# Second half: double-buffered output tile and layer-2 PSUM, single layer-1 PSUM, GELUs issued in pairs

A Trainium2 kernel in raw Bass, reviewed for correctness before it was run.

## The reference

~~~python
import numpy as np
import jax
import jax.numpy as jnp
def _softmax(x, axis=-1):
    return jax.nn.softmax(x, axis=axis)
def _gelu(x):
    return jax.nn.gelu(x, approximate=True)
def _silu(x):
    return jax.nn.silu(x)
def _sigmoid(x):
    return jax.nn.sigmoid(x)
def _layernorm(x, axis=-1, eps=1e-5):
    m = jnp.mean(x, axis=axis, keepdims=True)
    v = jnp.var(x, axis=axis, keepdims=True)
    return (x - m) / jnp.sqrt(v + eps)
def _scatter_add(tgt, idx, src, axis=0):
    return tgt.at[idx].add(src)
def _segment_sum(src, seg, n):
    return jax.ops.segment_sum(src, seg, n)
kernel_name = 'mk_conv_preact_d1_conv_nchw64_947ccc'
def setup_inputs(seed: int = 0):
    np.random.seed(seed)
    _w = jnp.asarray
    def _rec_inputs():
        import jax
        import jax.numpy as jnp
        _gk = jax.random.key(seed)
        x = -0.0003929 + 0.9999 * jax.random.normal(jax.random.fold_in(_gk, 1), (16, 64, 128, 128), jnp.float32)
        return x
    x = _rec_inputs()
    def _L0_conv_setup():
        import jax, jax.numpy as jnp
        import numpy as np
        GRID_SIZE = 5
        SPLINE_ORDER = 3
        MODES = 16
        def make_grid():
            h = 2.0 / GRID_SIZE
            return jnp.arange(-SPLINE_ORDER, GRID_SIZE + SPLINE_ORDER + 1, dtype=jnp.float32) * h - 1.0
        def b_splines(x, grid):
            xe = x[..., None]
            bases = ((xe >= grid[:-1]) & (xe < grid[1:])).astype(x.dtype)
            for k in range(1, SPLINE_ORDER + 1):
                left = (xe - grid[:-(k + 1)]) / (grid[k:-1] - grid[:-(k + 1)])
                right = (grid[k + 1:] - xe) / (grid[k + 1:] - grid[1:-k])
                bases = left * bases[..., :-1] + right * bases[..., 1:]
            return bases
        def kan_linear(x, base_w, spline_w, scaler, grid):
            base = jax.nn.silu(x) @ base_w.T
            b = b_splines(x, grid)
            spline = jnp.einsum('nik,oik->no', b, spline_w * scaler[..., None])
            return base + spline
        def spectral_conv2d(x, w1, w2):
            b, c, h, w = x.shape
            x_ft = jnp.fft.rfft2(x)
            out_ft = jnp.zeros((b, c, h, w // 2 + 1), dtype=jnp.complex64)
            out_ft = out_ft.at[:, :, :MODES, :MODES].set(jnp.einsum('bixy,ioxy->boxy', x_ft[:, :, :MODES, :MODES], w1))
            out_ft = out_ft.at[:, :, -MODES:, :MODES].set(jnp.einsum('bixy,ioxy->boxy', x_ft[:, :, -MODES:, :MODES], w2))
            return jnp.fft.irfft2(out_ft, s=(h, w))
        key = jax.random.key(seed)
        ks = jax.random.split(key, 13)
        c = 64
        sc = 1.0 / c
        inp = {'x': jax.random.normal(ks[0], (16, c, 128, 128), dtype=jnp.float32), 'spec_w1_r': jax.random.normal(ks[1], (c, c, MODES, MODES), dtype=jnp.float32) * sc, 'spec_w1_i': jax.random.normal(ks[2], (c, c, MODES, MODES), dtype=jnp.float32) * sc, 'spec_w2_r': jax.random.normal(ks[3], (c, c, MODES, MODES), dtype=jnp.float32) * sc, 'spec_w2_i': jax.random.normal(ks[4], (c, c, MODES, MODES), dtype=jnp.float32) * sc, 'conv_w': jax.random.normal(ks[5], (c, c), dtype=jnp.float32) * 0.05, 'conv_b': jax.random.normal(ks[6], (c,), dtype=jnp.float32) * 0.05, 'k1_base': jax.random.normal(ks[7], (c, c), dtype=jnp.float32) * 0.05, 'k1_spline': jax.random.normal(ks[8], (c, c, GRID_SIZE + SPLINE_ORDER), dtype=jnp.float32) * 0.05, 'k1_scaler': jax.random.normal(ks[9], (c, c), dtype=jnp.float32) * 0.05 + 1.0, 'k2_base': jax.random.normal(ks[10], (c, c), dtype=jnp.float32) * 0.05, 'k2_spline': jax.random.normal(ks[11], (c, c, GRID_SIZE + SPLINE_ORDER), dtype=jnp.float32) * 0.05, 'k2_scaler': jax.random.normal(ks[12], (c, c), dtype=jnp.float32) * 0.05 + 1.0}
        return inp
    _L0_conv_all = _L0_conv_setup()
    _L0_conv_in = {k: v for k, v in _L0_conv_all.items() if k in ('spec_w1_r', 'spec_w1_i', 'spec_w2_r', 'spec_w2_i', 'conv_w', 'conv_b', 'k1_base', 'k1_spline', 'k1_scaler', 'k2_base', 'k2_spline', 'k2_scaler', )}
    del _L0_conv_all
    return {
        "x": x,
        "L0_conv_spec_w1_r": _L0_conv_in["spec_w1_r"],
        "L0_conv_spec_w1_i": _L0_conv_in["spec_w1_i"],
        "L0_conv_spec_w2_r": _L0_conv_in["spec_w2_r"],
        "L0_conv_spec_w2_i": _L0_conv_in["spec_w2_i"],
        "L0_conv_conv_w": _L0_conv_in["conv_w"],
        "L0_conv_conv_b": _L0_conv_in["conv_b"],
        "L0_conv_k1_base": _L0_conv_in["k1_base"],
        "L0_conv_k1_spline": _L0_conv_in["k1_spline"],
        "L0_conv_k1_scaler": _L0_conv_in["k1_scaler"],
        "L0_conv_k2_base": _L0_conv_in["k2_base"],
        "L0_conv_k2_spline": _L0_conv_in["k2_spline"],
        "L0_conv_k2_scaler": _L0_conv_in["k2_scaler"],
    }
def reference(x, L0_conv_spec_w1_r, L0_conv_spec_w1_i, L0_conv_spec_w2_r, L0_conv_spec_w2_i, L0_conv_conv_w, L0_conv_conv_b, L0_conv_k1_base, L0_conv_k1_spline, L0_conv_k1_scaler, L0_conv_k2_base, L0_conv_k2_spline, L0_conv_k2_scaler):
    import jax
    import jax.numpy as jnp
    def _L0_conv_ref(x, spec_w1_r, spec_w1_i, spec_w2_r, spec_w2_i, conv_w, conv_b, k1_base, k1_spline, k1_scaler, k2_base, k2_spline, k2_scaler):
        import jax, jax.numpy as jnp
        import numpy as np
        GRID_SIZE = 5
        SPLINE_ORDER = 3
        MODES = 16
        def make_grid():
            h = 2.0 / GRID_SIZE
            return jnp.arange(-SPLINE_ORDER, GRID_SIZE + SPLINE_ORDER + 1, dtype=jnp.float32) * h - 1.0
        def b_splines(x, grid):
            xe = x[..., None]
            bases = ((xe >= grid[:-1]) & (xe < grid[1:])).astype(x.dtype)
            for k in range(1, SPLINE_ORDER + 1):
                left = (xe - grid[:-(k + 1)]) / (grid[k:-1] - grid[:-(k + 1)])
                right = (grid[k + 1:] - xe) / (grid[k + 1:] - grid[1:-k])
                bases = left * bases[..., :-1] + right * bases[..., 1:]
            return bases
        def kan_linear(x, base_w, spline_w, scaler, grid):
            base = jax.nn.silu(x) @ base_w.T
            b = b_splines(x, grid)
            spline = jnp.einsum('nik,oik->no', b, spline_w * scaler[..., None])
            return base + spline
        def spectral_conv2d(x, w1, w2):
            b, c, h, w = x.shape
            x_ft = jnp.fft.rfft2(x)
            out_ft = jnp.zeros((b, c, h, w // 2 + 1), dtype=jnp.complex64)
            out_ft = out_ft.at[:, :, :MODES, :MODES].set(jnp.einsum('bixy,ioxy->boxy', x_ft[:, :, :MODES, :MODES], w1))
            out_ft = out_ft.at[:, :, -MODES:, :MODES].set(jnp.einsum('bixy,ioxy->boxy', x_ft[:, :, -MODES:, :MODES], w2))
            return jnp.fft.irfft2(out_ft, s=(h, w))
        grid = make_grid()
        w1 = spec_w1_r + 1j * spec_w1_i
        w2 = spec_w2_r + 1j * spec_w2_i
        x1 = spectral_conv2d(x, w1, w2)
        x2 = jnp.einsum('bchw,oc->bohw', x, conv_w) + conv_b[None, :, None, None]
        y = x1 + x2
        b, c, h, w = y.shape
        y_flat = y.transpose(0, 2, 3, 1).reshape(-1, c)
        y_flat = kan_linear(y_flat, k1_base, k1_spline, k1_scaler, grid)
        y_flat = kan_linear(y_flat, k2_base, k2_spline, k2_scaler, grid)
        y = y_flat.reshape(b, h, w, c).transpose(0, 3, 1, 2)
        return jax.nn.gelu(y, approximate=False)
    def _gn(v, G=32, eps=1e-5):
        B_, C_, H_, W_ = v.shape
        g = v.reshape(B_, G, C_ // G, H_, W_)
        m = jnp.mean(g, axis=(2, 3, 4), keepdims=True)
        s = jnp.var(g, axis=(2, 3, 4), keepdims=True)
        return ((g - m) / jnp.sqrt(s + eps)).reshape(v.shape)
    def _ln_c(v, eps=1e-6):
        m = jnp.mean(v, axis=1, keepdims=True)
        s = jnp.var(v, axis=1, keepdims=True)
        return (v - m) / jnp.sqrt(s + eps)
    def _ln_t(v, eps=1e-5):
        m = jnp.mean(v, axis=-1, keepdims=True)
        s = jnp.var(v, axis=-1, keepdims=True)
        return (v - m) / jnp.sqrt(s + eps)
    def _to_tokens(v):
        B_, C_, H_, W_ = v.shape
        return v.reshape(B_, C_, H_ * W_).transpose(0, 2, 1)
    def _from_tokens(t, like):
        B_, C_, H_, W_ = like.shape
        return t.transpose(0, 2, 1).reshape(B_, C_, H_, W_)
    x = x + _L0_conv_ref(_gn(x), L0_conv_spec_w1_r, L0_conv_spec_w1_i, L0_conv_spec_w2_r, L0_conv_spec_w2_i, L0_conv_conv_w, L0_conv_conv_b, L0_conv_k1_base, L0_conv_k1_spline, L0_conv_k1_scaler, L0_conv_k2_base, L0_conv_k2_spline, L0_conv_k2_scaler)
    return x
_drawn_inputs = setup_inputs
def setup_inputs(seed=0):
    import zlib
    import numpy as np
    out = dict(_drawn_inputs(seed))
    spreads = {}
    factors = {'L0_conv_spec_w1_r': 7.278,
     'L0_conv_spec_w1_i': 7.287,
     'L0_conv_spec_w2_r': 7.275,
     'L0_conv_spec_w2_i': 7.292,
     'L0_conv_conv_b': 2.862,
     'L0_conv_k1_scaler': 8.0,
     'L0_conv_k2_scaler': 8.0}
    for name, (base, spread) in spreads.items():
        noise = np.random.default_rng([zlib.crc32(name.encode()), seed]).standard_normal(out[name].shape)
        drawn = base * np.exp(spread * noise) if base else spread * noise
        out[name] = jnp.asarray(drawn.astype(out[name].dtype))
    for name, factor in factors.items():
        out[name] = (out[name] * factor).astype(out[name].dtype)
    return out
~~~

## The kernel before

This version passed the check below.

Parts that the change does not touch are left out, as marked.

~~~python
from contextlib import ExitStack
import numpy as np
import concourse.bass as bass
from concourse import mybir
F32 = mybir.dt.float32
ALU = mybir.AluOpType
ACT = mybir.ActivationFunctionType
AX = mybir.AxisListType
P = 128
B, C, H, W = 16, 64, 128, 128
G = 32
CG = C // G
MODES = 16
EPS = 1e-5
ORDER, GRID = 3, 5
KNOT = 2.0 / GRID
NB = GRID + ORDER
EDGE = (NB + ORDER) * KNOT / 2
KNOTS = [(k + 0.5) * KNOT for k in range(NB // 2 + 1)]
NK = len(KNOTS)
F_SILU, F_X, F_ABS, F_CUBES, F_SQUARE, F_CUBE = 0, 1, 2, 3, 3 + 2 * NK, 4 + 2 * NK
NF = 5 + 2 * NK
NS = MODES + 1
NU = 2 * MODES + 1
CH_GRP = 8
N_GRP = C // CH_GRP
MIX_ROWS = 8
MIX_BUFS = 3
MIX_CHUNKS = 2 * MODES // MIX_ROWS
S_BANK = 8
PAIRS = B // 2
TN = 1024
TH = TN // W
TILES_PAIR = H * W // TN
TILES = PAIRS * TILES_PAIR
MM = 512
RING = 2
HH = TH // 2
# ... lines 39 to 61 left out
def build(nc, x, w1_r, w1_i, w2_r, w2_i, conv_w, conv_b, k1_base, k1_spline, k1_scaler,
          k2_base, k2_spline, k2_scaler, dft_h, dft_w, inv_h, inv_w, pick, ident, out):
    modes_dram = nc.dram_tensor("modes_scratch", [2 * MODES, 2 * B, MODES * C], F32, kind="Internal").ap()
    rows_dram = nc.dram_tensor("rows_scratch", [B, H, 2 * MODES * C], F32, kind="Internal").ap()
    with ExitStack() as keep:
        def held(name, shape):
            return keep.enter_context(nc.sbuf_tensor(name, shape, F32))
# ... lines 69 to 78 left out
        x_loaded = keep.enter_context(nc.semaphore("x_loaded"))
        rows_loaded = keep.enter_context(nc.semaphore("rows_loaded"))
        inverse_rows(nc, locals())
        second_half(nc, locals())
def first_half(nc, t):
    with ExitStack() as ctx:
        def sb(name, shape):
            return ctx.enter_context(nc.sbuf_tensor(name, shape, F32))
# ... lines 87 to 91 left out
        with ExitStack() as inner:
            t["rs_signed"] = inner.enter_context(nc.sbuf_tensor("rs_signed", [P, 2, B], F32))
            t["mix_w"] = [inner.enter_context(nc.sbuf_tensor(f"mix_w{i}", [P, C, MIX_ROWS, MODES], F32))
                          for i in range(MIX_BUFS)]
            t["modes_doubled"] = [inner.enter_context(nc.semaphore(f"modes_doubled{i}")) for i in range(2)]
            t["mix_loaded"] = [inner.enter_context(nc.semaphore(f"mix_loaded{k}")) for k in range(MIX_CHUNKS)]
            statistics(nc, t)
            mix_modes(nc, t)
def load_mix_part(nc, t, k, part, o0, n_o):
    half, rows = k // (MODES // MIX_ROWS), k % (MODES // MIX_ROWS) * MIX_ROWS
    src = ((t["w1_r"], t["w1_i"]), (t["w2_r"], t["w2_i"]))[half][part]
    nc.sync.dma_start(t["mix_w"][k % MIX_BUFS][part * C:(part + 1) * C, bass.ds(o0, n_o)],
                      src[:, bass.ds(o0, n_o), rows:rows + MIX_ROWS, :]).then_inc(t["mix_loaded"][k], 16)
def place(j):
    if isinstance(j, int):
        return j // TILES_PAIR, j % TILES_PAIR, j % RING, j % 2
    return (j >> 4) & (PAIRS - 1), j & (TILES_PAIR - 1), j & (RING - 1), j & 1
def tile_in_dram(a, pair, k):
    v = a.rearrange("(p i) c (t h) w -> p (i c) t (h w)", i=2, h=TH)
    return v[bass.ds(pair, 1), :, bass.ds(k, 1), :].rearrange("p c t n -> (p c) (t n)")
def load_tile(sp, t, where):
    pair, k, slot, par = where
    x_in = t["x"].rearrange("(p i) c (t n h) w -> p t n c i (h w)", i=2, n=2, h=HH)
# ... lines 115 to 124 left out
def prepare_weights(nc, t):
    conv_two, conv_bias, kan_w, inv_w_sb = t["conv_two"], t["conv_bias"], t["kan_w"], t["inv_w_sb"]
    with ExitStack() as ctx:
        def sb(name, shape):
            return ctx.enter_context(nc.sbuf_tensor(name, shape, F32))
        def sem(name):
            return ctx.enter_context(nc.semaphore(name))
        PAD = ORDER + 1
# ... lines 133 to 142 left out
        turned = [ctx.enter_context(nc.psum_tensor(f"turned{i}", [P, C], F32)) for i in range(2)]
# ... lines 144 to 149 left out
        def _(sp):
# ... lines 151 to 155 left out
            for dst, src in loads:
                sp.dma_start(dst, src).then_inc(natural_loaded, 16)
            for d in range(2):
                sp.dma_start(conv_bias[d * C:(d + 1) * C, :],
# ... lines 160 to 162 left out
            for l in range(2):
                sp.wait_ge(bias_ready, l + 1)
                sp.dma_start(t["kan_b"][l][C:P, :], t["kan_b"][l][0:C, :]).then_inc(consts_loaded, 16)
            sp.wait_ge(consts_loaded, 80)
        n_loads = 1 + 2 * 3 + 2
        @block.vector
        def _(dve):
# ... lines 170 to 177 left out
            for l in range(2):
# ... lines 179 to 222 left out
                nc.vector.tensor_copy(m[:, F_ABS, :], first)
                nc.vector.tensor_reduce(t["kan_b"][l][0:C, :], zero, AX.X, ALU.add).then_inc(bias_ready, 1)
                link(nc.vector.memset(both[l][:], 0.0))
                nc.vector.tensor_copy(mats[l][:, :, 1, :], mats[l][:, :, 0, :]).then_inc(doubled, 1)
# ... lines 227 to 242 left out
def forward(nc, t):
    modes, stats = t["modes"], t["stats"]
    with ExitStack() as ctx:
        def sb(name, shape):
            return ctx.enter_context(nc.sbuf_tensor(name, shape, F32))
        def sem(name):
            return ctx.enter_context(nc.semaphore(name))
        PARTS = 8
        QC = C // PARTS
# ... lines 252 to 255 left out
        along_h = [ctx.enter_context(nc.psum_tensor(f"along_h{i}", [P, CH_GRP, NU], F32)) for i in range(4)]
        along_w = [ctx.enter_context(nc.psum_tensor(f"along_w{i}", [C, S_BANK, 2, 2 * MODES], F32)) for i in range(3)]
# ... lines 258 to 265 left out
        def _(sp):
            def load(par, b):
                for q in range(PARTS):
                    src = t["x"][b].rearrange("c h w -> h c w") if isinstance(b, int) else \
                        t["x"][bass.ds(b, 1)].rearrange("a c h w -> h (a c) w")
                    sp.dma_start(img[:, par, q * QC:(q + 1) * QC, :],
                                 src[:, q * QC:(q + 1) * QC, :]).then_inc(img_loaded[par][q], 16)
            sp.dma_start(dft_h_sb[:], t["dft_h"]).then_inc(tables_loaded, 16)
            sp.dma_start(dft_w_sb[:], t["dft_w"]).then_inc(tables_loaded, 16)
            load(0, 0)
            load(1, 1)
            with sp.Fori(1, B // 2) as b2:
                for par in range(2):
                    sp.wait_ge(modes_kept, 2 * b2 + par)
                    load(par, 2 * b2 + par)
        @block.vector
        def _(dve):
            with dve.Fori(0, B // 2) as b2:
                for par in range(2):
                    b = 2 * b2 + par
                    for q in range(PARTS):
                        dve.wait_ge(img_loaded[par][q], 16 * (b2 + 1))
                        for g in range(q * QC // CG, (q + 1) * QC // CG):
                            ins = nc.vector.bn_stats(stats[:, bass.ds(b, 1), g, :],
# ... lines 290 to 298 left out
        def _(pe):
            pe.sem_inc(modes_kept, 1)
            pe.wait_ge(tables_loaded, 32)
            with pe.Fori(0, B // 2) as b2:
                for par in range(2):
                    b = 2 * b2 + par
                    for g in range(N_GRP):
                        if g % (QC // CH_GRP) == 0:
                            pe.wait_ge(img_loaded[par][g * CH_GRP // QC], 16 * (b2 + 1))
                        pe.wait_ge(freq_ready, N_GRP * b + (g + 1))
                        for c in range(CH_GRP):
# ... lines 310 to 322 left out
        @block.scalar
        def _(act):
            act.sem_inc(freq_ready, 4)
            with act.Fori(0, B // 2) as b2:
                for par in range(2):
                    b = 2 * b2 + par
                    for g in range(N_GRP):
                        act.wait_ge(along_h_done, N_GRP * b + (g + 1))
                        nc.scalar.activation(freq[:, par, :, CH_GRP * g:CH_GRP * (g + 1)],
                                             along_h[g % 4][:].rearrange("p c u -> p u c"),
                                             ACT.Copy).then_inc(freq_ready, 1)
def statistics(nc, t):
    modes, stats = t["modes"], t["stats"]
    conv_two, conv_bias, image_rs, pair_bias = t["conv_two"], t["conv_bias"], t["image_rs"], t["pair_bias"]
    with ExitStack() as ctx:
        def sb(name, shape):
            return ctx.enter_context(nc.sbuf_tensor(name, shape, F32))
        def sem(name):
            return ctx.enter_context(nc.semaphore(name))
# ... lines 342 to 357 left out
        ps_mean = ctx.enter_context(nc.psum_tensor("ps_mean", [P, B, G], F32))
        ps_var = ctx.enter_context(nc.psum_tensor("ps_var", [P, B, G], F32))
        ps_bias = [ctx.enter_context(nc.psum_tensor(f"ps_bias{i}", [P, PAIRS], F32)) for i in range(2)]
# ... lines 361 to 366 left out
        def _(sp):
            sp.dma_start(pick_sb[:], t["pick"]).then_inc(pick_loaded, 16)
            for k, ss in enumerate((slice(0, S_BANK), slice(S_BANK, NS))):
                for part in range(2):
                    src = modes[0:C, ss, :, part * MODES:(part + 1) * MODES, :]
                    dst = modes[C:P, ss, :, (1 - part) * MODES:(2 - part) * MODES, :]
                    sp.dma_start(dst.rearrange("p s g k b -> p (s g) (k b)"),
                                 src.rearrange("p s g k b -> p (s g) (k b)")).then_inc(t["modes_doubled"][k], 16)
                for part in range(2):
                    load_mix_part(nc, t, k, part, 0, C)
# ... lines 377 to 394 left out
        @block.scalar
        def _(act):
            act.wait_ge(var_ready, 1)
            nc.scalar.activation(root[:], var[:], ACT.Sqrt).then_inc(root_ready, 1)
        @block.vector
        def _(dve):
# ... lines 401 to 412 left out
            nc.vector.scalar_tensor_tensor(out=dev_sq[:], in0=dev[:], scalar=float(n_half), in1=dev[:],
                                           op0=ALU.mult, op1=ALU.mult).then_inc(dev_ready, 1)
            def pick_own(k, src, dst):
                link(nc.vector.tensor_tensor(picked[:, k], src[:], pick_sb[:].unsqueeze(1).to_broadcast([P, B, G]),
                                             ALU.mult))
                link(nc.vector.tensor_reduce(dst[:], picked[:, k], AX.X, ALU.add))
            dve.wait_ge(pick_loaded, 16)
            pick_own(0, mean_bg, mean_c)
            dve.wait_ge(var_done, 1)
            pick_own(1, ps_var, var)
            link(nc.vector.tensor_scalar(var[:], var[:], EPS, None, ALU.add))
            dve.sem_inc(var_ready, 1)
            dve.wait_ge(root_ready, 1)
            link(nc.vector.reciprocal(quot[:], root[:]))
            link(nc.vector.tensor_tensor(quot[:], quot[:], var[:], ALU.mult))
            link(nc.vector.tensor_tensor(doubled[:], quot[:], root[:], ALU.add))
            link(nc.vector.tensor_scalar(doubled[:], doubled[:], 0.5, None, ALU.mult))
            link(nc.vector.reciprocal(rs_c[:], doubled[:]))
# ... lines 431 to 437 left out
            for i in range(2):
                rows = slice(i * C, (i + 1) * C)
                link(nc.vector.tensor_scalar(pair_bias[rows, :], ps_bias[i][rows, :], -1.0, conv_bias[rows, 0:1],
                                             ALU.mult, ALU.add))
            for part in range(2):
                link(nc.vector.tensor_copy(t["rs_signed"][:, part, :], rs_c[:]))
            link(nc.vector.tensor_scalar(t["rs_signed"][C:P, 0, :], rs_c[C:P, :], -1.0, None, ALU.mult))
            dve.wait_ge(t["modes_doubled"][0], 32)
            for half in range(2):
                rows = slice(half * C, (half + 1) * C)
                dc = modes[rows, 0, 0, half * MODES, :]
                link(nc.vector.scalar_tensor_tensor(out=dc, in0=mean_c[rows, :], scalar=-float(H * W), in1=dc,
                                                    op0=ALU.mult, op1=ALU.add))
def mix_modes(nc, t):
    modes, modes_dram, rs_signed = t["modes"], t["modes_dram"], t["rs_signed"]
    with ExitStack() as ctx:
        def sb(name, shape):
            return ctx.enter_context(nc.sbuf_tensor(name, shape, F32))
        def sem(name):
            return ctx.enter_context(nc.semaphore(name))
        normed = [sb(f"normed{i}", [P, MODES + 1, 2, B]) for i in range(2)]
        mixed = [sb(f"mixed{i}", [2 * B, MODES * C]) for i in range(2)]
        ps = [ctx.enter_context(nc.psum_tensor(f"mix_ps{i}", [C, 2, MM], F32)) for i in range(2)]
# ... lines 461 to 464 left out
        CHUNK = MIX_ROWS // 2
        @block.vector
        def _(dve):
            nc.vector.memset(normed[0][:, MODES, :, :], 0.0).then_inc(cleared, 1)
            nc.vector.memset(normed[1][:, MODES, :, :], 0.0).then_inc(cleared, 1)
            for quarter in range(4):
# ... lines 471 to 473 left out
                with dve.Fori(0, S_BANK // 2) as x2:
                    for u in range(2):
                        xx = 2 * x2 + (u + x0)
                        s = xx if half == 0 else xx * -1 + MODES
                        dve.wait_ge(mix_done, xx + (MODES * half + 1))
                        nc.vector.tensor_tensor(
                            normed[u][:, 0:MODES, :, :].rearrange("p k r b -> p r k b"),
                            modes[:, bass.ds(s, 1), half, :, :].rearrange("p s (r k) b -> p (s r) k b", r=2),
                            rs_signed[:].unsqueeze(2).to_broadcast([P, 2, MODES, B]),
                            ALU.mult).then_inc(normed_ready, 1)
        @block.tensor
        def _(pe):
            pe.sem_inc(mix_done, 2)
            pe.wait_ge(cleared, 2)
            for k in range(MIX_CHUNKS):
                pe.wait_ge(t["mix_loaded"][k], 32 if k < 2 else 16 * MIX_ROWS)
                with pe.Fori(0, CHUNK) as x2:
                    for u in range(2):
# ... lines 492 to 494 left out
                        for ky in range(MODES):
                            ins = nc.tensor.matmul(
                                ps[u][:, ky // 8, (ky % 8) * C:(ky % 8 + 1) * C],
                                normed[u][:, ky:ky + 2, :, :].rearrange("p k r b -> p (k r b)"),
                                t["mix_w"][k % MIX_BUFS][:, :, bass.ds(row, 1), ky].rearrange("p o x -> p (o x)"),
                                start=True, stop=True)
                        ins.then_inc(mix_done, 1)
        @block.scalar
        def _(act):
            act.sem_inc(mix_kept, 2)
            act.sem_inc(stored[0], 16)
            act.sem_inc(stored[1], 16)
            with act.Fori(0, MODES) as x2:
                for u in range(2):
                    act.wait_ge(mix_done, 2 * x2 + (u + 3))
                    act.wait_ge(stored[u], 16 * (x2 + 1))
                    nc.scalar.activation(mixed[u][:], ps[u][0:2 * B, :, :].rearrange("p a n -> p (a n)"),
                                         ACT.Copy).then_inc(mix_kept, 1)
        @block.sync
        def _(sp):
            for k in range(MIX_CHUNKS):
                if MIX_BUFS <= k + 2 < MIX_CHUNKS:
                    sp.wait_ge(mix_done, MIX_ROWS * k + 2)
                with sp.Fori(0, CHUNK) as x2:
                    for u in range(2):
                        n = 2 * x2 + (u + MIX_ROWS * k)
                        sp.wait_ge(mix_kept, n + 3)
                        sp.dma_start(modes_dram[bass.ds(n, 1)].rearrange("a q f -> (a q) f"),
                                     mixed[u][:]).then_inc(stored[u], 16)
                        if k + 2 < MIX_CHUNKS:
# ... lines 525 to 527 left out
def inverse_rows(nc, t):
    modes_dram, rows_dram = t["modes_dram"], t["rows_dram"]
    with ExitStack() as ctx:
        def sb(name, shape):
            return ctx.enter_context(nc.sbuf_tensor(name, shape, F32))
        def sem(name):
            return ctx.enter_context(nc.semaphore(name))
        K = 4 * MODES
        BANKS = 2 * MODES * C // MM
# ... lines 537 to 539 left out
        ps = [[ctx.enter_context(nc.psum_tensor(f"rows_ps{u}{k}", [H, MM], F32)) for k in range(BANKS)]
# ... lines 541 to 545 left out
        rows_stored = [[sem(f"rows_stored{p}{u}") for u in range(2)] for p in range(2)]
        src = modes_dram.rearrange("k (q b) f -> (k q) b f", b=B)
        block = ctx.enter_context(nc.Block())
        @block.sync
        def _(sp):
            def load(pair, p):
                for u in range(2):
                    sp.dma_start(spec[p][u * K:(u + 1) * K, :],
                                 src[:, bass.ds(2 * pair + u, 1), :].rearrange("k b f -> k (b f)"))\
                      .then_inc(spec_loaded[p], 16)
            def store(pair, p, u):
                sp.dma_start(rows_dram[bass.ds(2 * pair + u, 1)].rearrange("a h f -> (a h) f"),
                             rows[p][u][:]).then_inc(rows_stored[p][u], 16)
            for u in range(2):
# ... lines 560 to 569 left out
            for u in range(2):
                sp.wait_ge(rows_stored[0][u], 32)
            load_tile(sp, t, place(0))
            for pair in range(PAIRS - 2, PAIRS):
                for u in range(2):
                    sp.wait_ge(rows_kept[u], BANKS * (pair + 2))
                    store(pair, pair % 2, u)
                if pair == PAIRS - 2:
                    sp.wait_ge(t["x_loaded"], 32)
                    sp.wait_ge(t["rows_loaded"], 64)
                    load_tile(sp, t, place(1))
            for p in range(2):
                for u in range(2):
                    sp.wait_ge(rows_stored[p][u], 16 * (PAIRS // 2 + 1))
        @block.tensor
        def _(pe):
            pe.wait_ge(inv_h_loaded, 32)
            pe.wait_ge(inv_h_zero, 2)
            with pe.Fori(0, PAIRS // 2) as pair2:
                for p in range(2):
                    pair = 2 * pair2 + p
                    pe.wait_ge(spec_loaded[p], 32 * (pair2 + 1))
                    for k in range(BANKS):
                        for u in range(2):
                            pe.wait_ge(rows_kept[u], BANKS * pair + (k + 1))
                            part, cols = k // (BANKS // 2), k % (BANKS // 2) * MM
                            nc.tensor.matmul(ps[u][k][:], inv_h_sb[u][:, part, :], spec[p][:, cols:cols + MM],
                                             start=True, stop=True).then_inc(rows_done[u], 1)
        def keep(eng, u, copy):
# ... lines 599 to 601 left out
            with eng.Fori(0, PAIRS // 2) as pair2:
                for p in range(2):
                    eng.wait_ge(rows_stored[p][u], 16 * (pair2 + 1))
                    for k in range(BANKS):
                        eng.wait_ge(rows_done[u], 2 * BANKS * pair2 + (BANKS * p + k + 1))
                        copy(rows[p][u][:, k * MM:(k + 1) * MM], ps[u][k][:]).then_inc(rows_kept[u], 1)
        @block.scalar
        def _(act):
            keep(act, 0, lambda dst, src_: nc.scalar.activation(dst, src_, ACT.Copy))
        @block.vector
        def _(dve):
# ... lines 613 to 616 left out
def second_half(nc, t):
    x, out, kan_w, kan_b, conv_two, inv_w_sb, image_rs, pair_bias = (
        t[n] for n in ("x", "out", "kan_w", "kan_b", "conv_two", "inv_w_sb", "image_rs", "pair_bias"))
    x_ring, rows, x_loaded, rows_loaded = (t[n] for n in ("x_ring", "rows_t", "x_loaded", "rows_loaded"))
    with ExitStack() as ctx:
        def sb(name, shape):
            return ctx.enter_context(nc.sbuf_tensor(name, shape, F32))
        def ps(name):
            return ctx.enter_context(nc.psum_tensor(name, [P, TN], F32))
        def sem(name):
            return ctx.enter_context(nc.semaphore(name))
        consts = [sb(f"consts{p}", [P, 1]) for p in range(2)]
        conv_t = [sb(f"conv_t{p}", [P, P]) for p in range(2)]
        X = [sb(f"X{l}", [P, TN]) for l in range(2)]
        S = [sb(f"S{l}", [P, TN]) for l in range(2)]
        clipped = [sb(f"clipped{l}", [P, TN]) for l in range(2)]
        size = [sb(f"size{l}", [P, TN]) for l in range(2)]
        square = [sb(f"square{l}", [P, TN]) for l in range(2)]
        offset = [[sb(f"offset{l}{q}", [P, TN]) for q in range(NK)] for l in range(2)]
        cube = [[sb(f"cube{q}{side}", [P, TN]) for side in "rl"] for q in range(NK)]
        inner_cube = sb("inner_cube", [P, TN])
        act_out = sb("act_out", [P, TN])
        knot = [sb(f"knot{q}", [P, 1]) for q in range(NK)]
        y_ps, l2_ps = ps("y_ps"), ps("l2_ps")
        l1_ps = [ps("l1_ps0"), ps("l1_ps1")]
        out_stored = sem("out_stored")
        consts_ready, conv_ready, knots_ready = sem("consts_ready"), sem("conv_ready"), sem("knots_ready")
        y_done = sem("y_done")
        X_ready = [sem("X0_ready"), sem("X1_ready")]
        S_ready = [sem("S0_ready"), sem("S1_ready")]
        clip_ready = [sem("clip0_ready"), sem("clip1_ready")]
        size_ready = [sem("size0_ready"), sem("size1_ready")]
        offset_ready = [sem("offset0_ready"), sem("offset1_ready")]
        square_ready = [sem("square0_ready"), sem("square1_ready")]
        cube_ready = [sem("cube0_ready"), sem("cube1_ready")]
        used = [sem("used0"), sem("used1")]
        USES = NK + 1
        gelu_ready = sem("gelu_ready")
        x_added = sem("x_added")
        seen, seen_by_sp, seen_by_pool = sem("seen"), sem("seen_by_sp"), sem("seen_by_pool")
        first, last = -1, TILES - 1
        LOOP0, LOOP1 = 2, TILES - 4
        assert (LOOP1 - LOOP0) % 2 == 0
        def steps(eng, body):
            for i in range(first, LOOP0):
                body(i, i)
            with eng.Fori(0, (LOOP1 - LOOP0) // 2) as turn:
                for u in range(2):
                    body(2 * turn + (LOOP0 + u), LOOP0 + u)
            for i in range(LOOP1, last + 1):
                body(i, i)
        def work(i, like):
            return [(0, i + 1, like + 1)] * (like < last) + [(1, i, like)] * (like >= 0)
        def following(i, like, layer):
            if layer == 0 and like >= 0:
                return 1, i, like, False
            if layer == 0:
                return 0, i + 2, like + 2, True
            if like + 2 <= last:
                return 0, i + 2, like + 2, False
            if like + 1 <= last:
                return 1, i + 1, like + 1, True
            return None
        def tile_of(ring, j):
            slot = j % RING if isinstance(j, int) else j & (RING - 1)
            return ring[:, slot, :] if isinstance(slot, int) else ring[:, bass.ds(slot, 1), :].rearrange("p a n -> p (a n)")
        block = ctx.enter_context(nc.Block())
        @block.sync
        def _(sp):
            def store(where):
                sp.dma_start(tile_in_dram(out, *where[:2]), act_out[:]).then_inc(out_stored, 16)
            AHEAD = 4
            for j in range(2, AHEAD):
                sp.wait_ge(y_done, j)
                load_tile(sp, t, place(j))
            with sp.Fori(AHEAD, TILES) as j:
                loaded, stored = place(j), place(j - AHEAD)
                sp.wait_ge(y_done, j)
                sp.sem_inc(seen_by_sp, 1)
                load_tile(sp, t, loaded)
                sp.wait_ge(x_added, 16 * (j - (AHEAD - 1)))
                store(stored)
            for j in range(TILES - AHEAD, TILES):
                sp.wait_ge(x_added, 16 * (j + 1))
                store(place(j))
            sp.wait_ge(out_stored, 16 * TILES)
        @block.gpsimd
        def _(pool):
            with pool.Fori(0, TILES) as j:
                pool.wait_ge(gelu_ready, j + 1)
                pool.sem_inc(seen_by_pool, 1)
                pool.dma_start(act_out[:], tile_in_dram(x, *place(j)[:2]), accum_op=ALU.add).then_inc(x_added, 16)
        @block.vector
        def _(dve):
            def prepare(j, par, like):
                pair = j // TILES_PAIR if isinstance(j, int) else (j >> 4) & (PAIRS - 1)
                if like >= 2:
                    dve.wait_ge(y_done, j - 1)
                    dve.wait_ge(S_ready[0], j - 1)
                nc.vector.tensor_copy(consts[par][:], pair_bias[:, bass.ds(pair, 1)]).then_inc(consts_ready, 1)
                for i in range(2):
                    nc.vector.tensor_scalar(conv_t[par][:, i * C:(i + 1) * C], conv_two[:],
                                            image_rs[:, bass.ds(2 * pair + i, 1)], None, ALU.mult).then_inc(conv_ready, 1)
            def clip(layer, tile, like):
                dve.wait_ge(X_ready[layer], tile + 1)
                if like >= 1:
                    dve.wait_ge(used[layer], USES * tile - (USES - 1))
                    dve.wait_ge(cube_ready[layer], (2 * NK + 1) * tile)
                nc.vector.tensor_scalar(clipped[layer][:], X[layer][:], -EDGE, EDGE,
                                        ALU.max, ALU.min).then_inc(clip_ready[layer], 1)
            def cubes(layer, tile, like, q):
                dve.wait_ge(offset_ready[layer], NK * tile + (q + 1))
                before = (1, tile - 2, like - 2) if layer == 0 else (0, tile + 1, like + 1)
                if like == 1 and layer == 0:
                    before = (0, tile - 1, like - 1)
                if like == last and layer == 1:
                    before = (1, tile - 1, like - 1)
                if before[2] >= 0:
                    dve.wait_ge(used[before[0]], USES * before[1] + (q + 1))
                for side, (a, op) in enumerate(((KNOTS[q], ALU.max), (-KNOTS[q], ALU.min))):
                    nc.vector.scalar_tensor_tensor(out=cube[q][side][:], in0=clipped[layer][:], scalar=a,
                                                   in1=offset[layer][q][:], op0=op,
                                                   op1=ALU.mult).then_inc(cube_ready[layer], 1)
                return before
            def cube_of_x(layer, tile, like, before):
                dve.wait_ge(square_ready[layer], tile + 1)
# ... lines 743 to 746 left out
            def step(i, like):
                for layer, tile, like_ in work(i, like):
                    after = following(i, like, layer)
                    for q in range(NK):
                        before = cubes(layer, tile, like_, q)
                        if q == 1 and after and not after[3]:
                            clip(*after[:3])
                        if q == 2 and layer == 0 and like + 3 <= last:
                            prepare(i + 3, (like + 3) % 2, like + 3)
                    cube_of_x(layer, tile, like_, before)
                    if after and after[3]:
                        clip(*after[:3])
            for j in range(2):
                prepare(j, j, j)
            for q in range(NK):
                nc.vector.memset(knot[q][:], -KNOTS[q]).then_inc(knots_ready, 1)
            clip(0, 0, 0)
            steps(dve, step)
        @block.scalar
        def _(act):
            def take(layer, tile, par, like):
                if layer == 0:
                    act.wait_ge(y_done, tile + 1)
                    act.wait_ge(consts_ready, tile + 1)
                    src, bias = y_ps, consts[par][:, 0:1]
                else:
                    act.wait_ge(used[0], USES * tile + USES)
                    src, bias = l1_ps[par], kan_b[0][:, 0:1]
                if like >= 1:
                    act.wait_ge(clip_ready[layer], tile)
                nc.scalar.activation(X[layer][:], src[:], ACT.Identity, bias=bias).then_inc(X_ready[layer], 1)
                if like >= 1:
                    act.wait_ge(used[layer], USES * tile - (USES - 1))
                nc.scalar.activation(S[layer][:], src[:], ACT.Silu, bias=bias).then_inc(S_ready[layer], 1)
            def squares(layer, tile, like):
                act.wait_ge(clip_ready[layer], tile + 1)
                nc.scalar.activation(size[layer][:], clipped[layer][:], ACT.Abs).then_inc(size_ready[layer], 1)
                act.wait_ge(size_ready[layer], tile + 1)
                for q in range(NK):
                    nc.scalar.activation(offset[layer][q][:], size[layer][:], ACT.Square,
                                         bias=knot[q][:, 0:1]).then_inc(offset_ready[layer], 1)
                if like >= 1:
                    act.wait_ge(used[layer], USES * tile)
                nc.scalar.activation(square[layer][:], size[layer][:], ACT.Square).then_inc(square_ready[layer], 1)
            def gelu(j, like):
                act.wait_ge(used[1], USES * j + USES)
                if like >= 1:
                    act.wait_ge(out_stored, 16 * j)
                nc.scalar.activation(act_out[:], l2_ps[:], ACT.Gelu, bias=kan_b[1][:, 0:1]).then_inc(gelu_ready, 1)
            def step(i, like):
                for layer, tile, like_ in work(i, like):
                    after = following(i, like, layer)
                    if after:
                        take(after[0], after[1], after[2] % 2, after[2])
                    if layer == 0 and like >= 1:
                        gelu(i - 1, like - 1)
                    if after:
                        squares(*after[:3])
                if like == last:
                    gelu(last - 1, last - 1)
                    gelu(last, last)
            act.wait_ge(knots_ready, NK)
            take(0, 0, 0, 0)
            squares(0, 0, 0)
            steps(act, step)
        @block.tensor
        def _(pe):
            def y(j, par, like):
                pe.wait_ge(x_loaded, 32 * (j + 1))
                pe.wait_ge(rows_loaded, 64 * (j + 1))
                pe.wait_ge(conv_ready, 2 * (j + 1))
                if not isinstance(j, int) or j > 0:
                    pe.wait_ge(S_ready[0], j)
                pe.sem_inc(seen, 1)
                src = tile_of(x_ring, j)
                for n in range(2):
                    for i in range(2):
                        half, image = slice(n * C, (n + 1) * C), slice(i * C, (i + 1) * C)
                        nc.tensor.matmul(y_ps[image, n * MM:(n + 1) * MM], conv_t[par][half, image],
                                         src[half, i * MM:(i + 1) * MM], start=True, stop=False, skip_group_check=True,
                                         tile_position=(n * C, i * C))
                for h in range(HH):
                    for n in range(2):
                        for i in range(2):
                            half, image = slice(n * C, (n + 1) * C), slice(i * C, (i + 1) * C)
                            at = n * MM + h * W
                            ins = nc.tensor.matmul(y_ps[image, at:at + W], rows[half, par, h, :], inv_w_sb[half, i, :],
                                                   start=False, stop=(h == HH - 1), skip_group_check=True,
                                                   tile_position=(n * C, i * C))
                ins.then_inc(y_done, 1)
            def product(dst, layer, f, src):
                pe.sem_inc(seen, 1)
                for n in range(TN // MM):
                    for r in range(2):
                        rows_, cols = slice(r * C, (r + 1) * C), slice(n * C, (n + 1) * C)
                        ins = nc.tensor.matmul(dst[cols, r * MM:(r + 1) * MM], kan_w[layer][rows_, f, :],
                                               src[rows_, n * MM:(n + 1) * MM], start=(f == 0), stop=(f == NF - 1),
                                               tile_position=(r * C, n * C))
                return ins
            def step(i, like):
                if like + 2 <= last:
                    y(i + 2, like % 2, like)
                for layer, tile, like_ in work(i, like):
                    dst = l1_ps[like_ % 2] if layer == 0 else l2_ps
                    pe.wait_ge(S_ready[layer], tile + 1)
                    if layer == 0 and like_ >= 2:
                        pe.wait_ge(S_ready[1], tile - 1)
                    if layer == 1 and like_ >= 1:
                        pe.wait_ge(gelu_ready, tile)
                    product(dst, layer, F_SILU, S[layer])
                    pe.wait_ge(size_ready[layer], tile + 1)
                    product(dst, layer, F_X, clipped[layer])
                    product(dst, layer, F_ABS, size[layer])
                    for q in range(NK):
                        for side in range(2):
                            pe.wait_ge(cube_ready[layer], (2 * NK + 1) * tile + (2 * q + side + 1))
                            ins = product(dst, layer, F_CUBES + 2 * q + side, cube[q][side])
                        ins.then_inc(used[layer], 1)
                    pe.wait_ge(square_ready[layer], tile + 1)
                    product(dst, layer, F_SQUARE, square[layer])
                    pe.wait_ge(cube_ready[layer], (2 * NK + 1) * tile + (2 * NK + 1))
                    product(dst, layer, F_CUBE, inner_cube).then_inc(used[layer], 1)
            y(0, 0, -2)
            steps(pe, step)
_INS = ["x", "spec_w1_r", "spec_w1_i", "spec_w2_r", "spec_w2_i", "conv_w", "conv_b", "k1_base", "k1_spline",
        "k1_scaler", "k2_base", "k2_spline", "k2_scaler"]
def kernel(**inputs):
    import numpy as _np
    import concourse.bacc as _bacc
    from concourse import mybir as _mybir
# ... lines 877 to 879 left out
    for name in _INS:
        a = _np.ascontiguousarray(inputs[name if name == "x" else f"L0_conv_{name}"])
        arrays[f"in_{name}_dram"] = a
        args.append(nc.dram_tensor(f"in_{name}_dram", a.shape, _mybir.dt.from_np(a.dtype), kind="ExternalInput").ap())
    for name, a in tables().items():
        arrays[f"{name}_dram"] = a
        args.append(nc.dram_tensor(f"{name}_dram", a.shape, _mybir.dt.from_np(a.dtype), kind="ExternalInput").ap())
    out = nc.dram_tensor("out_0_dram", (B, C, H, W), _mybir.dt.float32, kind="ExternalOutput").ap()
    build(nc, *args, out)
    r = _run(nc, [arrays], core_ids=[0])
    return r.results[0]["out_0_dram"]
~~~

## The change

The change issues two GELUs back to back on every second step, so that the scalar engine groups its Gelu activations instead of alternating with the other functions on every tile. To hold two finished layer-2 results, `l2_ps` becomes a pair and `l1_ps` shrinks to one tensor, which leaves the PSUM total unchanged. `act_out` gains a second slot so that one tile can be accumulated and stored while the next is written. The waits on `S_ready[1]`, `gelu_ready` and `out_stored` are shifted to match the new buffer depths.

~~~diff
--- before.py
+++ after.py
@@ -634,12 +634,12 @@
         square = [sb(f"square{l}", [P, TN]) for l in range(2)]
         offset = [[sb(f"offset{l}{q}", [P, TN]) for q in range(NK)] for l in range(2)]
         cube = [[sb(f"cube{q}{side}", [P, TN]) for side in "rl"] for q in range(NK)]
         inner_cube = sb("inner_cube", [P, TN])
-        act_out = sb("act_out", [P, TN])
+        act_out = sb("act_out", [P, 2, TN])
         knot = [sb(f"knot{q}", [P, 1]) for q in range(NK)]
-        y_ps, l2_ps = ps("y_ps"), ps("l2_ps")
-        l1_ps = [ps("l1_ps0"), ps("l1_ps1")]
+        y_ps, l1_ps = ps("y_ps"), ps("l1_ps")
+        l2_ps = [ps("l2_ps0"), ps("l2_ps1")]
         out_stored = sem("out_stored")
         consts_ready, conv_ready, knots_ready = sem("consts_ready"), sem("conv_ready"), sem("knots_ready")
         y_done = sem("y_done")
         X_ready = [sem("X0_ready"), sem("X1_ready")]
@@ -679,13 +679,16 @@
             return None
         def tile_of(ring, j):
             slot = j % RING if isinstance(j, int) else j & (RING - 1)
             return ring[:, slot, :] if isinstance(slot, int) else ring[:, bass.ds(slot, 1), :].rearrange("p a n -> p (a n)")
+        def out_tile(par):
+            return act_out[:, par, :] if isinstance(par, int) else \
+                act_out[:, bass.ds(par, 1), :].rearrange("p a n -> p (a n)")
         block = ctx.enter_context(nc.Block())
         @block.sync
         def _(sp):
             def store(where):
-                sp.dma_start(tile_in_dram(out, *where[:2]), act_out[:]).then_inc(out_stored, 16)
+                sp.dma_start(tile_in_dram(out, *where[:2]), out_tile(where[3])).then_inc(out_stored, 16)
             AHEAD = 4
             for j in range(2, AHEAD):
                 sp.wait_ge(y_done, j)
                 load_tile(sp, t, place(j))
@@ -704,9 +707,10 @@
         def _(pool):
             with pool.Fori(0, TILES) as j:
                 pool.wait_ge(gelu_ready, j + 1)
                 pool.sem_inc(seen_by_pool, 1)
-                pool.dma_start(act_out[:], tile_in_dram(x, *place(j)[:2]), accum_op=ALU.add).then_inc(x_added, 16)
+                where = place(j)
+                pool.dma_start(out_tile(where[3]), tile_in_dram(x, *where[:2]), accum_op=ALU.add).then_inc(x_added, 16)
         @block.vector
         def _(dve):
             def prepare(j, par, like):
                 pair = j // TILES_PAIR if isinstance(j, int) else (j >> 4) & (PAIRS - 1)
@@ -770,9 +774,9 @@
                     act.wait_ge(consts_ready, tile + 1)
                     src, bias = y_ps, consts[par][:, 0:1]
                 else:
                     act.wait_ge(used[0], USES * tile + USES)
-                    src, bias = l1_ps[par], kan_b[0][:, 0:1]
+                    src, bias = l1_ps, kan_b[0][:, 0:1]
                 if like >= 1:
                     act.wait_ge(clip_ready[layer], tile)
                 nc.scalar.activation(X[layer][:], src[:], ACT.Identity, bias=bias).then_inc(X_ready[layer], 1)
                 if like >= 1:
@@ -789,17 +793,19 @@
                     act.wait_ge(used[layer], USES * tile)
                 nc.scalar.activation(square[layer][:], size[layer][:], ACT.Square).then_inc(square_ready[layer], 1)
             def gelu(j, like):
                 act.wait_ge(used[1], USES * j + USES)
-                if like >= 1:
-                    act.wait_ge(out_stored, 16 * j)
-                nc.scalar.activation(act_out[:], l2_ps[:], ACT.Gelu, bias=kan_b[1][:, 0:1]).then_inc(gelu_ready, 1)
+                if like >= 2:
+                    act.wait_ge(out_stored, 16 * j - 16)
+                nc.scalar.activation(act_out[:, like % 2, :], l2_ps[like % 2][:], ACT.Gelu,
+                                     bias=kan_b[1][:, 0:1]).then_inc(gelu_ready, 1)
             def step(i, like):
                 for layer, tile, like_ in work(i, like):
                     after = following(i, like, layer)
                     if after:
                         take(after[0], after[1], after[2] % 2, after[2])
-                    if layer == 0 and like >= 1:
+                    if layer == 0 and like >= 2 and like % 2 == 0:
+                        gelu(i - 2, like - 2)
                         gelu(i - 1, like - 1)
                     if after:
                         squares(*after[:3])
                 if like == last:
@@ -846,14 +852,14 @@
             def step(i, like):
                 if like + 2 <= last:
                     y(i + 2, like % 2, like)
                 for layer, tile, like_ in work(i, like):
-                    dst = l1_ps[like_ % 2] if layer == 0 else l2_ps
+                    dst = l1_ps if layer == 0 else l2_ps[like_ % 2]
                     pe.wait_ge(S_ready[layer], tile + 1)
-                    if layer == 0 and like_ >= 2:
-                        pe.wait_ge(S_ready[1], tile - 1)
-                    if layer == 1 and like_ >= 1:
-                        pe.wait_ge(gelu_ready, tile)
+                    if layer == 0 and like_ >= 1:
+                        pe.wait_ge(S_ready[1], tile)
+                    if layer == 1 and like_ >= 2:
+                        pe.wait_ge(gelu_ready, tile - 1)
                     product(dst, layer, F_SILU, S[layer])
                     pe.wait_ge(size_ready[layer], tile + 1)
                     product(dst, layer, F_X, clipped[layer])
                     product(dst, layer, F_ABS, size[layer])
~~~

## The check

The check is the build for the chip, then a run in the instruction-level simulator with its race detector on. The run must end, and the outputs must be finite and agree with the reference within bounds. The ways it can end:

A. it passes
B. a data race: two accesses to the same memory (SBUF, PSUM or DRAM) that nothing orders, a PSUM bank conflict among them
C. a semaphore race: a wait that different increments can meet, or an increment or clear that is not ordered with a wait and can change what the wait sees
D. deadlock or hang: instructions wait on each other for ever, whether the build finds the cycle, the simulator stops, or the run times out
E. NaN or inf turns up in an output or on the way
F. wrong values: finite, but they differ from the reference by more than the check allows
G. a read of memory that was never written or still holds another tile's data, or an access out of bounds
H. the build refuses the kernel: no space, an operand or instruction that the hardware rules do not allow, or a check of the builder such as low-precision accumulation
I. the chip stops the program with an error

## The review, before the run

Constants: TILES = 128, NK = 5, USES = 6, last = 127. `steps` runs i = -1, 0, 1 unrolled. It then loops over i = 2..123 with `like` fixed at 2 or 3, and unrolls 124..127.

**`act_out` reuse (data).** ACT writes slot j % 2, the Pool DMA accumulates x into it, and an SP DMA stores it. Tile j may overwrite the slot only after store(j-2) has landed.
- The guard is `if like >= 2: act.wait_ge(out_stored, 16 * j - 16)`.
- GELUs are now called as `gelu(i - 2, like - 2)` and `gelu(i - 1, like - 1)`, only for even `like`.
- In the loop `like` is 2, so these calls get 0 and 1. The guard is decided in Python, so no loop iteration emits it.
- Tiles 0 to 121 therefore never wait on `out_stored`. Only the unrolled tail (tiles 122 to 127) does. The old call passed 1 or 2 against `like >= 1`, so it always waited.

An indirect order might still exist, so take turn 1 (i = 4), gelu(3) into slot 1.
- ACT has seen `used[0]` for tile 4 and `used[1]` for tile 3, so PE has passed y(5) and therefore load 5.
- SP issued load 5 after `x_added` >= 16, which concerns tile 0.
- Nothing covers tile 1's accumulate or store(1), which SP issues after load 5.
- gelu(2) against store(0) is a different case: store(0) is issued before load 5.

The write is unordered, although in practice the store will usually have finished two steps earlier.

**`x_added` (semaphore).** Previously gelu(j) waited for store(j-1), so only one accumulate was ever in flight.
- Now gelu(0) and gelu(1) run in the same ACT step with no `out_stored` wait between them.
- Pool waits only for `gelu_ready`, so accumulates 0 and 1 may be outstanding together, both adding 16 to `x_added`.
- SP at j = 4 does `sp.wait_ge(x_added, 16 * (j - (AHEAD - 1)))`, that is >= 16, and stores tile 0. Either accumulate can supply that 16.
- The Trainium skill's DMA page says completions are not FIFO and asks for one semaphore per in-flight slot.
- Other parts of the kernel follow that rule: `stored[u]`, `rows_stored[p][u]`, `img_loaded[par][q]`. SP even waits on `x_loaded` before loading tile 1.

This ambiguity exists from step 2, before the first unsafe slot reuse at step 4. `out_stored` has the same weakness in the tail: 16 * (j-1) is awaited while store(j-1) may also be outstanding.

**`l1_ps` single.** PE layer 0 of tile t waits `S_ready[1]` >= t, so take(1, t-1) has finished both reads. The `like_ >= 1` test holds in the loop. Safe.

**`l2_ps` pair.** PE layer 1 of tile t waits `gelu_ready` >= t-1, so gelu(t-2) has read that half. The loop has `like_` 2 or 3, so the wait is emitted. Parities of `like` and tile agree. Safe.

**GELU coverage.** Step 2 does 0 and 1, and so on up to step 126 with 124 and 125. The end does 126 and 127. Each runs once and in order.

**Deadlock.** gelu(i-1) needs PE step i-1, and PE layer 1 of tile i needs only gelu(i-2). Load j+1 waits for accumulate j-4, whose GELU comes at ACT step j-2 at latest, before y(j+1) at PE step j-1. In the tail, gelu(126) needs store(124) and gelu(127) needs store(125), both reachable. No cycle.

**Space and shapes.** PSUM stays at 4 x 2 banks. `act_out` grows 4 KiB per partition, giving about 132 KiB of large tiles plus small constants and the ring, which fits. `place(j)[3]` gives the parity as `j % 2` or `j & 1`, and `out_tile` handles both. Arithmetic is unchanged.

Least trusted: the output path, that is `gelu`'s guard under the loop's `like`, together with the single `x_added` counter. A detector that works on ordering should object to one of them. The counter ambiguity comes first in program time. A detector that treats Pool DMAs as FIFO would report the slot overwrite instead.

Chances: A 4%, B 41%, C 49%, D 2%, E 0.5%, F 2%, G 0.5%, H 0.5%, I 0.5%.

Forecast: C

## The result

The version failed with a semaphore race.

~~~text
SemaphoreRace: Pool (I-3313) increments semaphore 186:x_added from 16 to 32 and is not ordered after SP (I-6307)'s wait for it >= 16, which can be met by Pool (I-3313) (incremented it to 16) and also by this update: on hardware the wait may pass after either.
~~~

## The repair

A later version passed the same check. Against the failing version:

~~~diff
--- before.py
+++ after.py
@@ -633,35 +633,35 @@
         size = [sb(f"size{l}", [P, TN]) for l in range(2)]
         square = [sb(f"square{l}", [P, TN]) for l in range(2)]
         offset = [[sb(f"offset{l}{q}", [P, TN]) for q in range(NK)] for l in range(2)]
         cube = [[sb(f"cube{q}{side}", [P, TN]) for side in "rl"] for q in range(NK)]
         inner_cube = sb("inner_cube", [P, TN])
         act_out = sb("act_out", [P, 2, TN])
         knot = [sb(f"knot{q}", [P, 1]) for q in range(NK)]
         y_ps, l1_ps = ps("y_ps"), ps("l1_ps")
         l2_ps = [ps("l2_ps0"), ps("l2_ps1")]
-        out_stored = sem("out_stored")
+        out_stored = [sem("out_stored0"), sem("out_stored1")]
         consts_ready, conv_ready, knots_ready = sem("consts_ready"), sem("conv_ready"), sem("knots_ready")
         y_done = sem("y_done")
         X_ready = [sem("X0_ready"), sem("X1_ready")]
         S_ready = [sem("S0_ready"), sem("S1_ready")]
         clip_ready = [sem("clip0_ready"), sem("clip1_ready")]
         size_ready = [sem("size0_ready"), sem("size1_ready")]
         offset_ready = [sem("offset0_ready"), sem("offset1_ready")]
         square_ready = [sem("square0_ready"), sem("square1_ready")]
         cube_ready = [sem("cube0_ready"), sem("cube1_ready")]
         used = [sem("used0"), sem("used1")]
         USES = NK + 1
         gelu_ready = sem("gelu_ready")
-        x_added = sem("x_added")
+        x_added = [sem("x_added0"), sem("x_added1")]
         seen, seen_by_sp, seen_by_pool = sem("seen"), sem("seen_by_sp"), sem("seen_by_pool")
         first, last = -1, TILES - 1
-        LOOP0, LOOP1 = 2, TILES - 4
+        LOOP0, LOOP1 = 4, TILES - 4
         assert (LOOP1 - LOOP0) % 2 == 0
         def steps(eng, body):
             for i in range(first, LOOP0):
                 body(i, i)
             with eng.Fori(0, (LOOP1 - LOOP0) // 2) as turn:
                 for u in range(2):
                     body(2 * turn + (LOOP0 + u), LOOP0 + u)
             for i in range(LOOP1, last + 1):
                 body(i, i)
@@ -674,48 +674,50 @@
                 return 0, i + 2, like + 2, True
             if like + 2 <= last:
                 return 0, i + 2, like + 2, False
             if like + 1 <= last:
                 return 1, i + 1, like + 1, True
             return None
         def tile_of(ring, j):
             slot = j % RING if isinstance(j, int) else j & (RING - 1)
             return ring[:, slot, :] if isinstance(slot, int) else ring[:, bass.ds(slot, 1), :].rearrange("p a n -> p (a n)")
-        def out_tile(par):
-            return act_out[:, par, :] if isinstance(par, int) else \
-                act_out[:, bass.ds(par, 1), :].rearrange("p a n -> p (a n)")
         block = ctx.enter_context(nc.Block())
         @block.sync
         def _(sp):
-            def store(where):
-                sp.dma_start(tile_in_dram(out, *where[:2]), out_tile(where[3])).then_inc(out_stored, 16)
+            def store(j, where, par):
+                sp.wait_ge(x_added[par], 8 * (j - par) + 16)
+                sp.sem_inc(seen_by_sp, 1)
+                sp.dma_start(tile_in_dram(out, *where[:2]), act_out[:, par, :]).then_inc(out_stored[par], 16)
             AHEAD = 4
             for j in range(2, AHEAD):
                 sp.wait_ge(y_done, j)
                 load_tile(sp, t, place(j))
-            with sp.Fori(AHEAD, TILES) as j:
-                loaded, stored = place(j), place(j - AHEAD)
-                sp.wait_ge(y_done, j)
-                sp.sem_inc(seen_by_sp, 1)
-                load_tile(sp, t, loaded)
-                sp.wait_ge(x_added, 16 * (j - (AHEAD - 1)))
-                store(stored)
+            with sp.Fori(AHEAD // 2, TILES // 2) as turn:
+                for par in range(2):
+                    j = 2 * turn + par
+                    loaded, stored = place(j), place(j - AHEAD)
+                    sp.wait_ge(y_done, j)
+                    sp.sem_inc(seen_by_sp, 1)
+                    load_tile(sp, t, loaded)
+                    store(j - AHEAD, stored, par)
             for j in range(TILES - AHEAD, TILES):
-                sp.wait_ge(x_added, 16 * (j + 1))
-                store(place(j))
-            sp.wait_ge(out_stored, 16 * TILES)
+                store(j, place(j), j % 2)
+            for par in range(2):
+                sp.wait_ge(out_stored[par], 8 * TILES)
         @block.gpsimd
         def _(pool):
-            with pool.Fori(0, TILES) as j:
-                pool.wait_ge(gelu_ready, j + 1)
-                pool.sem_inc(seen_by_pool, 1)
-                where = place(j)
-                pool.dma_start(out_tile(where[3]), tile_in_dram(x, *where[:2]), accum_op=ALU.add).then_inc(x_added, 16)
+            with pool.Fori(0, TILES // 2) as turn:
+                for par in range(2):
+                    j = 2 * turn + par
+                    pool.wait_ge(gelu_ready, j + 1)
+                    pool.sem_inc(seen_by_pool, 1)
+                    pool.dma_start(act_out[:, par, :], tile_in_dram(x, *place(j)[:2]),
+                                   accum_op=ALU.add).then_inc(x_added[par], 16)
         @block.vector
         def _(dve):
             def prepare(j, par, like):
                 pair = j // TILES_PAIR if isinstance(j, int) else (j >> 4) & (PAIRS - 1)
                 if like >= 2:
                     dve.wait_ge(y_done, j - 1)
                     dve.wait_ge(S_ready[0], j - 1)
                 nc.vector.tensor_copy(consts[par][:], pair_bias[:, bass.ds(pair, 1)]).then_inc(consts_ready, 1)
                 for i in range(2):
@@ -789,19 +791,19 @@
                 for q in range(NK):
                     nc.scalar.activation(offset[layer][q][:], size[layer][:], ACT.Square,
                                          bias=knot[q][:, 0:1]).then_inc(offset_ready[layer], 1)
                 if like >= 1:
                     act.wait_ge(used[layer], USES * tile)
                 nc.scalar.activation(square[layer][:], size[layer][:], ACT.Square).then_inc(square_ready[layer], 1)
             def gelu(j, like):
                 act.wait_ge(used[1], USES * j + USES)
                 if like >= 2:
-                    act.wait_ge(out_stored, 16 * j - 16)
+                    act.wait_ge(out_stored[like % 2], 8 * (j - like % 2))
                 nc.scalar.activation(act_out[:, like % 2, :], l2_ps[like % 2][:], ACT.Gelu,
                                      bias=kan_b[1][:, 0:1]).then_inc(gelu_ready, 1)
             def step(i, like):
                 for layer, tile, like_ in work(i, like):
                     after = following(i, like, layer)
                     if after:
                         take(after[0], after[1], after[2] % 2, after[2])
                     if layer == 0 and like >= 2 and like % 2 == 0:
                         gelu(i - 2, like - 2)
~~~

## Which parts matter

Each of these was run through the same check:

- the repair without its part at lines 683 to 685 (from `def out_tile(par):`) of the failing version: passed the check

## Why

**The fault.** Every accumulate DMA reports on one counter, `x_added`. The change removed the wait that kept only one accumulate in flight.

Before the change, gelu(j) for j >= 1 waited at `act.wait_ge(out_stored, 16 * j)` before its write, so stores 0 to j-1 had landed. SP issued store(j-1) only after its wait for `x_added` >= 16j. Accumulate j starts after gelu(j), so the increment from 16j to 16(j+1) always came after the wait for 16j.

After the change, the GELUs run in pairs. With `LOOP0` = 2, step i = 2 is the first loop trip, with `like` = 2. There ACT runs `gelu(i - 2, like - 2)` and `gelu(i - 1, like - 1)`, which are tiles 0 and 1. Their `like` values 0 and 1 fail `if like >= 2`, so neither waits on `out_stored`.

Pool waits only for `pool.wait_ge(gelu_ready, j + 1)`. Trips 0 and 1 can therefore both issue before either accumulate completes, and each adds 16 to `x_added`. SP at j = 4 waits for 16 * (4 - 3) = 16 and then stores tile 0. Either accumulate can supply that 16.

This is the message: the Pool update "from 16 to 32" is trip 1, and SP's wait for ">= 16" is at j = 4. Pool's I-3313 is named on both sides because it is one instruction in a loop.

**A second fault, by reading.** Loop trips have `like` 2 or 3, so the GELUs there get 0 or 1 and the guard is never emitted for tiles 0 to 121. From i = 4, the odd tiles, gelu(3) first, overwrite their `act_out` slot without waiting for the stores that read it. The tool stopped on the semaphore first, so no run shows this one.

Emitting the guard everywhere would not have cured the reported race. For tile 1 it would ask for 16 * 1 - 16 = 0. For later tiles it covers only store(j-2), so accumulates j-1 and j may still overlap (not run).

**What removes it.** Three parts form one chain.
- `x_added` becomes one semaphore per slot. Store(j) waits on its own with `8 * (j - par) + 16`, so the other slot's accumulate cannot meet the wait.
- `LOOP0` becomes 4. Loop trips then have `like` 4 or 5, the GELUs get 2 or 3, and the guard is emitted. Accumulate j+2 now follows gelu(j+2), which follows store(j), which follows SP's wait on that slot. The slot overwrite is closed too.
- `out_stored` is split likewise, with `8 * (j - like % 2)`. For tile 2 that is 16, exactly store(0). For tile 3 a shared counter would let store(2) stand in for store(1).

These lines restore a real order and do not merely silence the check. Unrolling the SP and Pool loops by two lets a Python `par` choose the semaphore.

**What has nothing to do with it.** The repair passed without its part at `def out_tile(par):`, so deleting that helper is tidying. The `l1_ps`/`l2_ps` exchange and its shifted waits stand unchanged in the passing version.

**Not settled.** The three parts were not run apart. That each is needed follows from reading. The added `sp.sem_inc(seen_by_sp, 1)` after the `x_added` wait was not separated out either.

## On a chip

Yes, it could do harm. The Trainium skill's page "DMA: Bandwidth & Descriptors" says that a DMA's 16 increments come from engines that finish independently, and that two in-flight DMAs sharing a semaphore were seen to pass a wait with stale data on trn2; here SP could store tile 0 while part of x is still missing from it. By the code, the loop's unguarded reuse of the `act_out` slots could also overwrite a tile before its store has read it; neither harm was run on a chip.

## The review in hindsight

The forecast was right. The deciding step was to ask what had kept accumulates apart: "Previously gelu(j) waited for store(j-1), so only one accumulate was ever in flight." It then showed that tiles 0 and 1 lack that wait and put SP's number beside it, ">= 16, and stores tile 0. Either accumulate can supply that 16." That is the tool's message, with the same counter and the same threshold.

It also placed the two faults in time, the counter from step 2 and the slot overwrite from step 4. That settled C over B, though only narrowly in the chances.

One point was left unsaid. It did not state that the `x_added` ambiguity would survive a correctly emitted guard, because a two-slot buffer allows two accumulates in flight by design. Saying so would have separated the cause of the reported race from the guard the loop drops.

## What to carry to other kernels

When a buffer goes from one slot to two, recheck every semaphore that counts its DMAs: the old single-slot wait may have been what kept one DMA in flight. Give each in-flight slot its own semaphore, and check that the next increment on it can start only after the earlier wait on it has passed, or after the increments that wait counts have been waited for, as SP does on `x_loaded` before loading tile 1. When a guard is chosen in Python by a stand-in index such as `like`, work out the values the loop body really passes, and move the loop's start if they fail the guard.
